# A change to a kernel

A Trainium2 kernel in raw Bass. Each change is traced through the code before it is run; then its result is given, and at the end why.

## The inputs

The reference program's inputs, by name, type and shape:

~~~text
x: int32 [8, 512]
L0_tok_W: float32 [8000, 192]
L0_attn_time_decay: float32 [192]
L0_attn_time_first: float32 [192]
L0_attn_time_mix_k: float32 [1, 1, 192]
L0_attn_time_mix_v: float32 [1, 1, 192]
L0_attn_time_mix_r: float32 [1, 1, 192]
L0_attn_Wk: float32 [192, 192]
L0_attn_Wv: float32 [192, 192]
L0_attn_Wr: float32 [192, 192]
L0_attn_Wo: float32 [192, 192]
L0_ffn_w_router: float32 [4, 192]
L0_ffn_gamma1: float32 [192]
L0_ffn_beta1: float32 [192]
L0_ffn_w1: float32 [1344, 192]
L0_ffn_b1: float32 [1344]
L0_ffn_w2: float32 [384, 960]
L0_ffn_b2: float32 [384]
L1_attn_ln1_w: float32 [192]
L1_attn_ln1_b: float32 [192]
L1_attn_ln2_w: float32 [192]
L1_attn_ln2_b: float32 [192]
L1_attn_in_proj_w: float32 [902, 192]
L1_attn_conv_w: float32 [512, 4]
L1_attn_conv_b: float32 [512]
L1_attn_dt_bias: float32 [6]
L1_attn_A_log: float32 [6]
L1_attn_D_skip: float32 [6]
L1_attn_ssm_norm_w: float32 [384]
L1_attn_out_proj_w: float32 [192, 384]
L1_attn_fc1_w: float32 [768, 192]
L1_attn_fc2_w: float32 [192, 384]
L1_ffn_Wr: float32 [192, 8]
L1_ffn_w1: float32 [8, 192, 768]
L1_ffn_w3: float32 [8, 192, 768]
L1_ffn_w2: float32 [8, 768, 192]
L1_ffn_s1: float32 [192, 768]
L1_ffn_s3: float32 [192, 768]
L1_ffn_s2: float32 [768, 192]
~~~

## The kernel

This version passes the check below. Parts that the changes do not touch are left out, as marked.

~~~python
from contextlib import ExitStack, contextmanager
import concourse.bass as bass
from concourse import mybir
ALU = mybir.AluOpType
ACT = mybir.ActivationFunctionType
F32 = mybir.dt.float32
BF16 = mybir.dt.bfloat16
I32 = mybir.dt.int32
AX_X = mybir.AxisListType.X
P = 128
C = 192
CH = C // 2
B, T = 8, 512
N = B * T
NB = N // P
J = T // P
# ... lines 17 to 56 left out
def setup_constants(kit):
    nc = kit.nc
    sb = tile_maker(nc, kit.ctx)
    kit.h = sb("h", [P, NB, C])
    kit.ident = sb("ident", [P, P])
    kit.ident16 = sb("ident16", [P, P], BF16)
    kit.minus_half = sb("minus_half", [P, 8])
    kit.passed = kit.pool_dma_sem("passed")
    made = kit.sem("const_made")
    with nc.Block() as block:
        @block.gpsimd
        def _(pool):
            pool.memset(kit.ident[:, :], 0.0).then_inc(made, 1)
            pool.memset(kit.ident16[:, :], 0.0).then_inc(made, 1)
            pool.memset(kit.minus_half[:, :], -0.5).then_inc(made, 1)
            pool.wait_ge(made, 3)
            for m in (kit.ident, kit.ident16):
                pool.affine_select(out=m[:, :], in_=m[:, :], compare_op=ALU.not_equal, fill=1.0, base=0,
                                   pattern=[[-1, P]], channel_multiplier=1).then_inc(made, 1)
            pool.wait_ge(made, 5)
def ln_stats(dve, src, stats, mv, var_eps, eps):
# ... lines 78 to 80 left out
    for j in range(J):
        dve.bn_aggr(mv[:, j, :], stats[:, j, :])
    dve.drain()
    return dve.tensor_scalar(var_eps[:, :], mv[:, :, 1], float(eps), None, ALU.add)
def ln_rstd(kit, pool, rstd, var_eps):
    return pool.tensor_tensor(rstd[:, :], var_eps[:, :], kit.minus_half[:, 0:J], ALU.pow)
def ln_apply(dve, out, src, mv, rstd):
    for j in range(J):
        last = dve.tensor_scalar(out[:, j, :], src[:, j, :], mv[:, j, 0:1], rstd[:, j:j + 1],
                                 ALU.subtract, ALU.mult)
    return last
# ... lines 92 to 96 left out
class MoeInputs:
    def __init__(self, sb):
# ... lines 99 to 106 left out
        self.mv = sb("c_mv", [P, J, 2])
# ... lines 108 to 124 left out
def embed_and_route(kit, a, x1, bands, dealt, moe, work, spare):
    nc = kit.nc
    R = B * EXPERTS0
    with kit.phase() as ctx:
        sb, ps = tile_maker(nc, ctx), psum_maker(nc, ctx)
        tokens = sb("tokens", [P, NB], I32)
        tok_f = sb("tok_f", [P, NB])
        in_vocab = sb("in_vocab", [P, NB])
        tok_tmp = sb("tok_tmp", [P, NB])
        row_of = sb("row_of", [P, NB], I32)
        stats = sb("stats", [P, 2, J, 6])
        mv = sb("mv", [P, 2, J, 2])
# ... lines 137 to 152 left out
        first = sb("first", [P, 3])
        mix = sb("mix", [P, 2, 3, 3])
        wm = sb("wm", [P, 3, 3, 2, C])
        wo = sb("wo", [P, 3, C])
        w_router = sb("w_router", [P, 2, EXPERTS0])
        x1T = sb("b_xT", [P, 2, 2, T])
        probs = sb("probs", [P, NB, EXPERTS0])
        peak = sb("peak", [P, NB])
        mass = sb("mass", [P, NB])
        bits = sb("bits", [P, 1], I32)
        cand = sb("b_cand", [P, 3], I32)
        next3 = sb("b_next3", [P, 3], I32)
        three = sb("b_three", [P, QUARTS, 3], I32)
        add = sb("b_add", [P, 1], I32)
        above = sb("b_above", [P, 1])
        reach = sb("b_reach", [P, 3])
        count3 = sb("b_count3", [P, 3])
        count = sb("count", [P, 1])
        room = sb("room", [P, 1])
        ps_w = ps("a_ps_w", [P, BANKS_A, T])
# ... lines 173 to 179 stand in the diff
        taken = qden[:, 1, 0:2 * P].rearrange("p (w t) -> p w t", w=2)
        ones, same, before = (away[:, 0, i * P:(i + 1) * P] for i in range(3))
        repeat = away[0:R, 1, 0:P]
        ps_s = ps_w[:, 0, 0:P]
        ps_b = ps_w[:, 1, 0:2 * J * R].rearrange("p (w j r) -> p w j r", w=2, j=J)
        ps_k = ps_w[:, 2, 0:8]
        ps_same = ps_w[:, 3, 0:P]
        (small_in, w_loaded, rows_ready, folded, zeroed, cleared, var_ready, rstd_ready, xn_ready, w_psum, w_read,
         met, gaps_ready, exps_ready, z_ready, out_psum, h_done, x1_ready, den_ready, logit_psum, logit_read) = kit.sems(
            "a_small_in a_w_loaded a_rows_ready a_folded a_zeroed a_cleared a_var_ready a_rstd_ready a_xn_ready a_w_psum "
            "a_w_read a_met a_gaps_ready a_exps_ready a_z_ready a_out_psum a_h_done a_x1_ready a_den_ready a_logit_psum "
            "a_logit_read")
        three_set, repeat_set, same_psum, same_ready, before_ready, counted, total_ready, ranked, offset_ready = kit.sems(
            "b_three_set b_repeat_set b_same_psum b_same_ready b_before_ready b_counted b_total_ready b_ranked b_offset_ready")
        shifted, exp_ready, probs_ready, score_psum, taken_ready, taken_psum = kit.sems(
            "b_shifted b_exp_ready b_probs_ready b_score_psum b_taken_ready b_taken_psum")
        moe_in, y_var, y_rstd, y_norm, y_scaled = kit.sems("a_moe_in a_y_var a_y_rstd a_y_norm a_y_scaled")
        rows_in = [kit.pool_dma_sem(f"a_rows_in{n}") for n in range(PAIRSEQ)]
        order = front_order()
        place = {key: n for n, key in enumerate(order)}
        block = ctx.enter_context(nc.Block())
        @block.sync
        def _(sp):
# ... lines 203 to 211 left out
            for e in range(E8):
                sp.dma_start(dealt[e * CAP:(e + 1) * CAP, :].rearrange("(p r) c -> p (r c)", p=P), zeros)\
# ... lines 214 to 222 left out
        def _(pool):
            def gather(p):
                for b in range(2 * J * p, 2 * J * (p + 1)):
                    pool.indirect_dma_start(
                        out=kit.h[:, b, :], out_offset=None, in_=a["emb"],
                        in_offset=bass.IndirectOffsetOnAxis(ap=row_of[:, b:b + 1], axis=0)
# ... lines 229 to 269 left out
        def _(dve):
            normed = [0]
            def norm_pair(p, into):
# ... lines 273 to 275 left out
                for u in range(2):
                    s = 2 * p + u
                    ln_stats(dve, kit.h[:, s * J:(s + 1) * J, :], stats[:, u], mv[:, u], var_eps[:, u], 1e-5)\
                        .then_inc(var_ready, 1)
                for u in range(2):
                    s = 2 * p + u
                    dve.wait_ge(rstd_ready, n + u + 1)
                    last = ln_apply(dve, into(u), kit.h[:, s * J:(s + 1) * J, :], mv[:, u], rstd[:, u])
# ... lines 284 to 289 left out
            def norm_sums(p):
                if p == 2:
                    dve.wait_ge(cleared, 16 * E8)
                norm_pair(p, lambda u: x1[:, (2 * p + u) * J:(2 * p + u + 1) * J, :]).then_inc(x1_ready, 1)
# ... lines 294 to 342 left out
            def add_rows(p):
                for u in range(2):
                    s = 2 * p + u
                    blocks = slice(s * J, (s + 1) * J)
                    dve.wait_ge(out_psum, s + 1)
                    dve.tensor_tensor(kit.h[:, blocks, :], kit.h[:, blocks, :], ps_rows[:, u * J:(u + 1) * J, 0:C],
# ... lines 349 to 356 left out
            dve.tensor_scalar(in_vocab[:, :], tok_f[:, :], float(VOCAB), None, ALU.is_lt)
            dve.tensor_scalar(tok_f[:, :], tok_f[:, :], 0.0, float(VOCAB), ALU.max, ALU.min)
            dve.drain()
            dve.tensor_tensor(in_vocab[:, :], in_vocab[:, :], tok_tmp[:, :], ALU.mult)
            dve.tensor_scalar(tok_f[:, :], tok_f[:, :], -float(VOCAB), None, ALU.add)
# ... lines 362 to 364 left out
            dve.tensor_scalar(row_of[:, :], tok_f[:, :], float(VOCAB), None, ALU.add).then_inc(rows_ready, 1)
            dve.memset(zeros, 0.0).then_inc(zeroed, 1)
# ... lines 367 to 383 left out
            for p in range(PAIRSEQ):
# ... lines 385 to 394 left out
                else:
                    ln_stats(dve, x1[:, 0:J, :], moe.stats, moe.mv, moe.var_eps, 1e-6).then_inc(y_var, 1)
                    dve.wait_ge(y_rstd, 1)
                    ln_apply(dve, moe.y[:, :, 0:C], x1[:, 0:J, :], moe.mv, moe.rstd).then_inc(y_norm, 1)
# ... lines 399 to 402 left out
            dve.tensor_copy(repeat.rearrange("p (j r) -> p j r", j=J),
                            kit.ident[0:R, 0:R].unsqueeze(1).broadcast_to([R, J, R])).then_inc(repeat_set, 1)
# ... lines 405 to 433 left out
            def two_bits(q):
                dve.wait_ge(total_ready, q + 1)
                dve.tensor_scalar(reach[:, :], ps_k[:, 4:7], float(CAP0), 0.0, ALU.is_ge, ALU.add, accum_out=above[:, :])
                dve.drain()
                dve.tensor_scalar(add[:, :], above[:, :], float(1 << (TOP_BIT - 1 - 2 * q)), None, ALU.mult)
# ... lines 439 to 452 left out
            dve.tensor_scalar(room[:, :], ps_k[:, 0:1], -1.0, float(CAP0), ALU.mult, ALU.add)
# ... lines 454 to 472 left out
        def _(pe):
# ... lines 474 to 478 left out
            def turned(p):
                pe.wait_ge(xn_ready, p + 1)
                for i in range(3):
                    dst = bank(("x", p, i))
                    for j in range(J):
                        last = pe.transpose(dst[:, j * P:(j + 1) * P], xn[:, j, i * P:(i + 1) * P], kit.ident[:, :])
# ... lines 485 to 534 left out
            def routed(p):
                pe.wait_ge(x1_ready, p + 1)
                for u in range(2):
                    for c in range(2):
                        n, rows = (P, slice(0, P)) if c == 0 else (C - P, slice(P, C))
                        dst = bank(("t", p, u, c))
                        for j in range(J):
                            last = pe.transpose(dst[0:n, j * P:(j + 1) * P], x1[:, (2 * p + u) * J + j, rows], kit.ident[:, :])
# ... lines 543 to 577 left out
            pe.transpose(ps_s, prob_rows[:, :, :, :].rearrange("p j b e -> p (j b e)"), kit.ident[:, :]).then_inc(score_psum, 1)
# ... lines 579 to 587 left out
            for w in range(2):
                last = pe.transpose(ps_b[:, w, :, :].rearrange("p j r -> p (j r)"), taken[:, w, :], kit.ident[:, :])
            last.then_inc(taken_psum, 1)
        @block.scalar
        def _(act):
# ... lines 593 to 595 left out
            def turned(p):
                if p > 1:
                    act.wait_ge(w_psum, place[("r", p - 2, 2)] + 1)
                for i in range(3):
                    act.activation(xT[:, p % 2, i, 1:T + 1], bank(("x", p, i)), ACT.Copy).then_inc(w_read, 1)
            def keys(p, i):
                if p > 0:
                    act.wait_ge(met, p)
                act.activation(kT[:, i, :], bank(("k", p, i)), ACT.Copy).then_inc(w_read, 1)
            def values(p, i):
                if p > 1:
                    act.wait_ge(z_ready, p - 1)
                act.activation(vT[:, p % 2, i, :], bank(("v", p, i)), ACT.Copy).then_inc(w_read, 1)
# ... lines 609 to 625 left out
            def routed(p):
                for u in range(2):
                    if p > 0:
                        act.wait_ge(logit_psum, 2 * (p - 1) + u + 1)
                    for c in range(2):
                        n = P if c == 0 else C - P
                        act.activation(x1T[0:n, u, c, :], bank(("t", p, u, c))[0:n, :], ACT.Copy).then_inc(w_read, 1)
# ... lines 633 to 671 left out
GS = 4 * J
LEAD = GS + 4
# ... lines 674 to 677 left out
def maxima_of(n):
    return [] if n in NO_MAXIMA else [LEAD + BETWEEN + n - sum(m < n for m in NO_MAXIMA)]
# ... lines 680 to 714 left out
def moe_attention_ffn(kit, a, x1, bands, moe, ssm, spread):
    nc = kit.nc
    with kit.phase() as ctx:
        sb, ps = tile_maker(nc, ctx), psum_maker(nc, ctx)
        gamma, beta, w1, w2_mlp, w2_att, b2 = moe.gamma, moe.beta, moe.w1, moe.w2_mlp, moe.w2_att, moe.b2
        stats, mv, var_eps, rstd, y = moe.stats, moe.mv, moe.var_eps, moe.rstd, moe.y
# ... lines 721 to 807 left out
        def _(pool):
            def finish_y(t):
                blocks = slice(t * J, (t + 1) * J)
# ... lines 811 to 818 left out
                for n, (lo, hi) in enumerate(BANDS):
                    pool.tensor_tensor(y[:, :, lo:hi], y[:, :, lo:hi], bc(bands[:, 0, blocks, n], hi - lo), ALU.mult)
                pool.tensor_copy(y[:, :, C], bands[:, 0, blocks, 0]).then_inc(y_ready, 1)
            def finish_h(t):
                blocks = slice(t * J, (t + 1) * J)
                pool.tensor_tensor(kit.h[:, blocks, :], kit.h[:, blocks, :], x1[:, blocks, :], ALU.add)
                pool.wait_ge(o_read, 2 * t + 2)
                for n, (lo, hi) in enumerate(BANDS):
                    pool.tensor_tensor(o[:, :, lo:hi], o[:, :, lo:hi], bc(bands[:, 1, blocks, n], hi - lo), ALU.mult)
                pool.drain()
                pool.tensor_tensor(kit.h[:, blocks, :], kit.h[:, blocks, :], o[:, :, :], ALU.add).then_inc(h_done, 1)
# ... lines 830 to 837 left out
            pool.tensor_tensor(last, last, x1[:, (B - 1) * J:B * J, :], ALU.add).then_inc(x_added, 1)
# ... lines 839 to 841 left out
        def _(dve):
            def norm_stats(t):
                blocks = slice(t * J, (t + 1) * J)
                dve.drain()
                ln_stats(dve, x1[:, blocks, :], stats, mv, var_eps, 1e-6).then_inc(var_ready, 1)
            def norm_apply(t):
                blocks = slice(t * J, (t + 1) * J)
                dve.wait_ge(rstd_ready, t)
                dve.wait_ge(w_psum, filled["y", t - 1, 1])
                ln_apply(dve, y[:, :, 0:C], x1[:, blocks, :], mv, rstd).then_inc(yn_ready, 1)
# ... lines 852 to 907 left out
            def between(t):
                for n in range(LEAD, LEAD + BETWEEN):
                    if n == LEAD + 2:
# ... lines 911 to 965 left out
            for n in range(LEAD + BETWEEN):
# ... lines 967 to 978 left out
            for k in range(2):
                o_copy(B - 1, k)
                two, blocks = slice(2 * k, 2 * k + 2), slice((B - 1) * J + 2 * k, (B - 1) * J + 2 * k + 2)
                for n, (lo, hi) in enumerate(BANDS):
                    dve.tensor_tensor(o[:, two, lo:hi], o[:, two, lo:hi], bc(bands[:, 1, blocks, n], hi - lo), ALU.mult)
# ... lines 984 to 986 left out
                dve.tensor_tensor(kit.h[:, blocks, :], kit.h[:, blocks, :], o[:, two, :], ALU.add)
        @block.tensor
        def _(pe):
# ... lines 990 to 992 left out
            def y_transpose(t, c):
# ... lines 994 to 996 left out
                for j in range(J):
                    last = pe.transpose(bank(key)[0:CH + c, j * P:(j + 1) * P], y[:, j, c * CH:(c + 1) * CH + c],
                                        kit.ident[:, :])
# ... lines 1000 to 1030 left out
            def max_transpose(t, g):
# ... lines 1032 to 1034 left out
                pe.transpose(bank(key)[0:4 * J, 0:P], neg_max[:, 4 * g:4 * g + 4, :], kit.ident[:, :])\
# ... lines 1036 to 1056 left out
            def att_transpose(t, g):
# ... lines 1058 to 1060 left out
                for j in range(J):
                    last = pe.transpose(bank(key)[:, j * P:(j + 1) * P], att[:, u, j * P:(j + 1) * P], kit.ident[:, :])
                last.then_inc(w_psum, 1)
            def xa_transpose(t, c):
# ... lines 1065 to 1067 left out
                for j in range(J):
                    last = pe.transpose(bank(key)[0:CH, j * P:(j + 1) * P], xa[:, j, c * CH:(c + 1) * CH],
                                        kit.ident[:, :])
# ... lines 1071 to 1088 left out
            def between(t):
                first = iter(range(LEAD, LEAD + BETWEEN))
# ... lines 1091 to 1150 left out
            for n in range(LEAD + BETWEEN):
# ... lines 1152 to 1166 left out
        def _(act):
            def y_copy(t, c):
                key = ("y", t, c)
                act.wait_ge(w_psum, filled[key])
                act.activation(yT[0:CH + c, c, :], bank(key)[0:CH + c, :], ACT.Copy).then_inc(w_by_act, 1)
# ... lines 1172 to 1175 left out
            def xa_copy(t, c):
                key = ("xa", t, c)
                act.wait_ge(w_psum, filled[key])
                act.activation(xaT[:, c, :], bank(key)[0:CH, :], ACT.Copy).then_inc(w_by_act, 1)
            def att_copy(t, g):
# ... lines 1181 to 1184 left out
                act.activation(att[:, (t * G3 + g) % 2, :], ps_a[:, :], ACT.Copy).then_inc(a_read, 1)
# ... lines 1186 to 1230 left out
        last, first = t >= 0, t + 1 < B
# ... lines 1232 to 1254 left out
class SsmInputs:
# ... lines 1256 to 1270 left out
    def norm_sums(self, dve, rows):
        for j in range(J):
            dve.bn_stats(self.stats1[:, j, :], rows[:, j, :])
# ... lines 1274 to 1282 left out
    def norm_rows(self, dve, rows, xm):
        for dst, k in ((self.y, 1), (xm, 0)):
            for j in range(J):
                dve.tensor_scalar(dst[:, j, 0:C], rows[:, j, :], self.mv1[:, j, 0:1], self.rstd1[:, k, j:j + 1],
# ... lines 1287 to 1294 left out
def state_space_block(kit, a, ssm):
    nc = kit.nc
    with kit.phase() as ctx:
# ... lines 1298 to 1354 left out
        (loaded, made, sel_ready, tables, picks, a_exp, w_scaled, w_psum, y_psum, c_moved, v1_ready, r1_ready, y_ready, abs_ready, e_ready, u_ready,
# ... lines 1356 to 1386 left out
        def _(pool):
# ... lines 1388 to 1390 left out
            def make():
                pool.memset(ones[:, :], 1.0).then_inc(made, 1)
                pool.memset(after16[:, :, :], 0.0).then_inc(made, 1)
                pool.wait_ge(made, 2)
                pool.affine_select(out=upto[:, :], in_=ones[:, :], compare_op=ALU.is_ge, fill=0.0, base=0,
                                   pattern=[[1, P]], channel_multiplier=-1).then_inc(made, 1)
                pool.affine_select(out=past[:, :], in_=ones[:, :], compare_op=ALU.is_ge, fill=0.0, base=-1,
                                   pattern=[[-1, P]], channel_multiplier=1).then_inc(made, 1)
                pool.affine_select(out=after16[:, :, :], in_=after16[:, :, :], compare_op=ALU.is_ge, fill=LOWEST_LOG,
                                   base=0, pattern=[[0, 4], [1, P]], channel_multiplier=-1).then_inc(made, 1)
# ... lines 1401 to 1421 left out
        def _(dve):
# ... lines 1423 to 1543 left out
            def apply_2(t):
                dve.wait_ge(r2_ready, t + 1)
                ln_apply(dve, y2[:, :, 0:C], x2, mv2, rstd2)
# ... lines 1547 to 1634 left out
        def _(pe):
# ... lines 1636 to 1642 left out
            def turn_rows(k, t, c):
# ... lines 1644 to 1650 left out
                for j in range(J):
                    last = pe.transpose(bank(key)[:, j * P:(j + 1) * P], src[:, j, c * P:(c + 1) * P], kit.ident[:, :])
# ... lines 1653 to 1659 left out
            def projections(*keys):
                for n, key in enumerate(keys):
# ... lines 1662 to 1671 left out
                    else:
                        w, col, rows = weights(key)
                        pe.matmul(bank(key), w[half, 1, col:col + P], rows[half, 1, :], start=True, stop=False)
                for key in keys:
# ... lines 1676 to 1679 left out
                    else:
                        w, col, rows = weights(key)
                        last = pe.matmul(bank(key), w[:, 0, col:col + P], rows[:, 0, :], start=False, stop=True)
                    last.then_inc(w_psum, 1)
            def running_sums(t):
                key = ("sums", t, 0)
                pe.wait_ge(log_ready, t + 1)
                if t == 0:
                    pe.wait_ge(made, 5)
# ... lines 1689 to 1719 left out
            def turn_x(t, j):
# ... lines 1721 to 1724 left out
                for m in range(KD):
                    last = pe.transpose(bank(key)[:, m * P:(m + 1) * P], conv[:, t % 2, m, j * P:(j + 1) * P],
                                        kit.ident[:, :])
                last.then_inc(w_psum, 1)
            def turn_b(t):
                key = ("bt", t, 0)
                free(key)
                for j in range(J):
                    last = pe.transpose(bank(key)[:, j * DS:(j + 1) * DS], conv[0:DS, t % 2, 3, j * P:(j + 1) * P],
                                        kit.ident[0:DS, 0:DS])
# ... lines 1735 to 1777 left out
            def turn_gated(t, j):
# ... lines 1779 to 1782 left out
                for m in range(KD):
                    last = pe.transpose(bank(key)[:, m * P:(m + 1) * P], yy[:, m, j * P:(j + 1) * P], kit.ident[:, :])
# ... lines 1785 to 1850 left out
        def _(act):
# ... lines 1852 to 1857 left out
            def x_copy(t, i):
# ... lines 1859 to 1864 left out
                act.activation(xin[:, m, TAPS - 1:], bank(key), ACT.Copy)
# ... lines 1866 to 1904 left out
            def cb_copy(t):
# ... lines 1906 to 1909 left out
                act.activation(cb[:, :, :].rearrange("p j n -> p (j n)"), bank(key), ACT.Copy).then_inc(by_act["cb"], 1)
            def b_copy(t):
                key = ("bt", t, 0)
                act.wait_ge(w_psum, place[key] + 1)
                act.activation(b_tm[:, :, :].rearrange("p j n -> p (j n)"), bank(key)[:, 0:J * DS], ACT.Copy)\
# ... lines 1915 to 1954 left out
                    for m in range(KD):
                        gate_silu(t, m)
                if t + 2 < B:
                    affine("y", t + 2, 0)
                    affine("y", t + 2, 1)
            act.activation(neg_a[:, :], neg_a[:, :], ACT.Exp).then_inc(a_exp, 1)
            affine("y", 0, 0)
            affine("y", 0, 1)
            act.wait_ge(sel_ready, 1)
            act.activation(unpick[:, :, :], bc(sel[:, :], P), ACT.Copy, scale=-1.0).then_inc(tables, 1)
            act.activation(pick_half[:, :, :], bc(sel[:, :], HP), ACT.Copy).then_inc(tables, 1)
            for t in range(-1, B):
                turn(t)
E8 = 8
INNER = 4 * C
IT = INNER // P
CAP = 1280
SLOTS = E8 * CAP
NOWHERE = float(1 << 20)
LO = P // E8
# ... lines 1975 to 1981 stand in the diff
TILES = E8 * CHUNKS
IP = IT // 2
FR = IT + 2
def past(eng, sem, n):
    if n > 0:
        eng.wait_ge(sem, n)
def experts_tower(kit, a, dealt, out, out_rows):
    nc = kit.nc
    with kit.phase() as ctx:
        sb, ps = tile_maker(nc, ctx), psum_maker(nc, ctx)
        V = [P, NB, E8]
        x1 = sb("e_x1", [P, NB, CX])
        xT = sb("e_xT", [P, B, 2, T])
        wr = sb("wr", [P, 2, E8])
        s13 = sb("e_s13", [P, 3, INNER])
        s2 = sb("e_s2", [P, IT, C])
        stats = sb("e_stats", [P, 2, J, 6])
        mv = sb("e_mv", [P, 2, J, 2])
        var_eps = sb("e_var_eps", [P, 2, J])
        rstd = sb("e_rstd", [P, 2, J])
        gate = sb("e_gate", [P, 2, T])
        f = sb("e_f", [P, FR, T])
        tag = sb("r_tag", [P, NB], I32)
        weight = sb("weight", [P, 2, NB])
        slot = sb("slot", [P, 2, NB], I32)
# ... lines 2007 to 2010 left out
        peak = sb("r_peak", [P, 2, NB])
        mass = sb("r_mass", [P, NB])
        slot_f = sb("slot_f", [P, 2, NB])
        rows = sb("r_rows", [P, 2, P])
# ... lines 2015 to 2020 left out
        before = sb("before", [P, P])
# ... lines 2022 to 2029 left out
        add = sb("r_add", [P, 1], I32)
# ... lines 2031 to 2038 left out
        xe = sb("m_x", [P, 2, CB, CX])
        xeT = sb("m_xT", [P, 2, 2, CT])
        w_of = sb("m_w_of", [P, 2, CB])
        row_of = sb("m_row_of", [P, 2, CB], I32)
# ... lines 2043 to 2047 left out
        ps_t = ps_ts[:, 0, :].rearrange("p (c n) -> p c n", c=2)
# ... lines 2049 to 2052 left out
        fe = f[:, :, :].rearrange("p m n -> p (m n)")[:, 0:2 * IT * CT].rearrange("p (k m n) -> p k m n", k=2, m=IT)
        gate_e = gate[:, :, :].rearrange("p b (k n) -> p b k n", k=2)
        ps_te = ps_ts[:, 0, :].rearrange("p (c n) -> p c n", c=2)
# ... lines 2056 to 2058 left out
        wr_in, s_in, var_ready, rstd_ready, xn_ready, dup_ready, xT_psum, xT_ready, logit_psum = kit.sems(
            "e_wr_in e_s_in e_var_ready e_rstd_ready e_xn_ready e_dup_ready e_xT_psum e_xT_ready e_logit_psum")
        g_psum, g_ready, u_psum, f_ready, o_psum, h_done, out_set = kit.sems(
            "e_g_psum e_g_ready e_u_psum e_f_ready e_o_psum e_h_done e_out_set")
        made, made_f, same_psum, same_ready, before_ready, shifted, exp_ready = kit.sems(
            "r_made r_made_f r_same_psum r_same_ready r_before_ready r_shifted r_exp_ready")
        score_ready, rows_psum, counted, total_ready, more_counted, more_total, slots_ready, slots_psum = kit.sems(
            "r_score_ready r_rows_psum r_counted r_total_ready r_more_counted r_more_total r_slots_ready r_slots_psum")
        slot_ready, w1_ready = kit.sems("r_slot_ready r_w1_ready")
        scattered = kit.pool_dma_sem("s_scattered")
        w_in = [kit.sem(f"m_w_in{u}") for u in range(2)]
        x_in = [kit.sem(f"m_x_in{k}") for k in range(2)]
        stored = kit.pool_dma_sem("m_stored")
        meta_ready, xeT_psum, xeT_ready, ge_psum, ge_ready, ue_psum, fe_ready, oe_psum, oe_ready, oe_free = kit.sems(
            "m_meta_ready m_xT_psum m_xT_ready m_g_psum m_g_ready m_u_psum m_f_ready m_o_psum m_o_ready m_o_free")
        block = ctx.enter_context(nc.Block())
        @block.sync
        def _(sp):
            def load_expert(e):
                for dst, src in ((w13e, a["w13e"]), (w2e, a["w2e"])):
                    sp.dma_start(dst[:, e % 2], src[e]).then_inc(w_in[e % 2], 16)
            sp.dma_start(wr[:, :, :], a["wr"]).then_inc(wr_in, 16)
            for dst, src in ((s13[:, :, :], a["s13"]), (s2[:, :, :], a["s2"])):
                sp.dma_start(dst, src).then_inc(s_in, 16)
# ... lines 2083 to 2089 stand in the diff
                sp.dma_start(out[:, blocks, :], kit.h[:, blocks, :]).then_inc(out_set, 16)
            for n in range(1, TILES):
# ... lines 2092 to 2099 stand in the diff
        @block.gpsimd
        def _(pool):
            def root(s):
                pool.wait_ge(var_ready, s + 1)
                past(pool, xn_ready, s - 1)
                ln_rstd(kit, pool, rstd[:, s % 2, :], var_eps[:, s % 2, :]).then_inc(rstd_ready, 1)
            root(0)
            pool.memset(hotT[:, :], 0.0).then_inc(made, 1)
            for e in range(E8):
                pool.memset(order[:, e:e + 1], float(E8 - e))
            root(1)
            pool.wait_ge(made, 1)
            pool.affine_select(out=hotT[:, :].rearrange("e (b f) -> e b f", f=E8),
                               in_=hotT[:, :].rearrange("e (b f) -> e b f", f=E8), compare_op=ALU.not_equal,
                               fill=1.0, base=0, pattern=[[0, LO], [-1, E8]], channel_multiplier=1)
            pool.memset(ones[:, :], 1.0)
            pool.iota(first_i[:, :], pattern=[[0, 1]], base=-1, channel_multiplier=CAP).then_inc(made, 1)
            root(2)
            for q in range(QUARTS):
                for n in range(3):
                    last = pool.memset(three[:, q, n:n + 1], (n + 1) << (TOP_BIT - 1 - 2 * q))
                if q == 7:
                    root(3)
            last.then_inc(made, 1)
            root(4)
# ... lines 2125 to 2131 stand in the diff
                               pattern=[[1, P]], channel_multiplier=-1).then_inc(before_ready, 1)
            root(7)
            pool.wait_ge(made, 5)
            pool.wait_ge(dup_ready, B)
            pool.wait_ge(slot_ready, 1)
# ... lines 2137 to 2158 stand in the diff
                if n + 1 < TILES:
                    meta(n + 1)
                if n == 0:
                    pool.wait_ge(out_set, B * 16)
                pool.wait_ge(meta_ready, n + 1)
                pool.wait_ge(oe_ready, n + 1)
                kit.apart(pool)
                for r in range(CB):
                    pool.indirect_dma_start(
                        out=out_rows, out_offset=bass.IndirectOffsetOnAxis(ap=row_of[:, n % 2, r:r + 1], axis=0),
                        in_=o[:, n % 2, r, :], in_offset=None, bounds_check=N - 1, oob_is_err=False,
                        compute_op=ALU.add).then_inc(stored, 16)
                pool.wait_ge(stored, (n + 1) * CB * 16)
                pool.sem_inc(oe_free, 1)
        @block.vector
        def _(dve):
            def norm_stats(s):
                dve.drain()
                ln_stats(dve, kit.h[:, s * J:(s + 1) * J, :], stats[:, s % 2], mv[:, s % 2], var_eps[:, s % 2], 1e-5)\
# ... lines 2178 to 2184 stand in the diff
                dve.wait_ge(g_ready, q + 1)
                dve.wait_ge(u_psum, q + 1)
                if m >= 2:
                    past(dve, o_psum, s)
                dve.tensor_tensor(f[:, q % FR, :], ps_u[:, q % 2, :], gate[:, q % 2, :], ALU.mult).then_inc(f_ready, 1)
            def residual(s):
                dve.wait_ge(o_psum, s + 1)
                blocks = slice(s * J, (s + 1) * J)
                dve.tensor_tensor(kit.h[:, blocks, :], kit.h[:, blocks, :], rows_of(ps_o)[:, :, 0:C], ALU.add)\
                   .then_inc(h_done, 1)
            norm_stats(0)
            norm_stats(1)
            norm_apply(0)
            for s in range(1, B):
                if s + 1 < B:
                    norm_stats(s + 1)
                norm_apply(s)
                hidden(s - 1)
                if s == 2:
                    dve.wait_ge(made, 2)
# ... lines 2205 to 2230 left out
                dve.tensor_reduce(mass[:, :], mark8[:, :, :], AX_X, ALU.max)
                dve.drain()
                dve.tensor_tensor(hot[k][:, :, :], mark8[:, :, :], bc(mass[:, :], E8), ALU.is_equal)
                dve.drain()
            dve.wait_ge(made, 3)
            best(0, probs)
            dve.scalar_tensor_tensor(out=probs2[:, :, :], in0=hot[0][:, :, :], scalar=-4.0, in1=probs[:, :, :],
                                     op0=ALU.mult, op1=ALU.add)
            residual(0)
            dve.drain()
            best(1, probs2)
            hidden(8)
            dve.tensor_tensor(mass[:, :], peak[:, 0, :], peak[:, 1, :], ALU.add)
            dve.drain()
            dve.tensor_scalar(mass[:, :], mass[:, :], 1e-9, None, ALU.max)
            dve.drain()
            dve.reciprocal(mass[:, :], mass[:, :])
            dve.drain()
            dve.tensor_tensor(weight[:, :, :], peak[:, :, :], mass[:, :].unsqueeze(1).broadcast_to([P, 2, NB]), ALU.mult)
            dve.drain()
# ... lines 2251 to 2257 stand in the diff
            dve.drain()
            dve.scalar_tensor_tensor(out=score[:, :, :], in0=rank8[:, :, :], scalar=-1.0, in1=score[:, :, :],
                                     op0=ALU.add, op1=ALU.add).then_inc(score_ready, 1)
            dve.memset(bits[:, :], 0)
            dve.tensor_copy(cand[:, :], three[:, 0, :])
            dve.wait_ge(rows_psum, 1)
            dve.tensor_copy(rows[:, :, :], ps_r)
            dve.drain()
            flat = rows[:, :, :].rearrange("p a b -> p (a b)")
            mark_flat = mark[:, :, :].rearrange("p a b -> p (a b)")
            def count_three(q):
                for n in range(3):
                    last = dve.tensor_scalar(mark3[:, n, :], flat, cand[:, n:n + 1].bitcast(F32), 0.0, ALU.is_ge, ALU.add,
                                             accum_out=count3[:, n:n + 1])
                last.then_inc(counted, 1)
                if q + 1 < QUARTS:
                    dve.tensor_tensor(next3[:, :], three[:, q + 1, :], bits[:, :].broadcast_to([P, 3]), ALU.bitwise_or)
            def two_bits(q):
                dve.wait_ge(total_ready, q + 1)
                dve.tensor_scalar(reach[:, :], ps_k[:, 4:7], float(CAP), 0.0, ALU.is_ge, ALU.add, accum_out=above[:, :])
                dve.drain()
                dve.tensor_scalar(add[:, :], above[:, :], float(1 << (TOP_BIT - 1 - 2 * q)), None, ALU.mult)
# ... lines 2280 to 2305 left out
            dve.tensor_scalar(tie[:, :, :], rows[:, :, :], kth, None, ALU.is_equal)
# ... lines 2307 to 2309 left out
            dve.tensor_scalar(room[:, :], ps_k[:, 1:2], -1.0, float(CAP), ALU.mult, ALU.add)
# ... lines 2311 to 2344 left out
                dve.wait_ge(ue_psum, q + 1)
                dve.tensor_tensor(fe[:, n % 2, 2 * i:2 * i + 2, :], ps_ue[i], gate_e[:, q % 2], ALU.mult)\
                   .then_inc(fe_ready, 1)
            def weighted(n):
                dve.wait_ge(oe_psum, n + 1)
                dve.wait_ge(meta_ready, n + 1)
                past(dve, oe_free, n - 1)
                for r in range(CB):
                    last = dve.tensor_scalar(o[:, n % 2, r, :], ps_oe[:, r, 0:C], w_of[:, n % 2, r:r + 1], None,
                                             ALU.mult)
                last.then_inc(oe_ready, 1)
            for n in range(TILES):
                for i in range(IP):
                    times_gate(n, i)
                if n > 0:
                    weighted(n - 1)
            weighted(TILES - 1)
        @block.tensor
        def _(pe):
            def turned(s, half):
                pe.wait_ge(dup_ready, s + 1)
# ... lines 2366 to 2373 stand in the diff
                for j in range(J):
                    n, here = (s * J + j) * E8, slice(j * P, (j + 1) * P)
                    pe.matmul(ps_l[:, n:n + E8], xT[:, s, 0, here], wr[:, 0, :], start=True, stop=False)
                    last = pe.matmul(ps_l[:, n:n + E8], xT[:, s, 1, here], wr[:, 1, :], start=False, stop=True)
                last.then_inc(logit_psum, 1)
            def main(q):
                s, here = q // IT, slice(q % IT * P, (q % IT + 1) * P)
                past(pe, g_ready, q - 1)
                pe.matmul(ps_g[:, q % 2, :], s13[:, 0, here], xT[:, s, 0, :], start=True, stop=False)
                past(pe, f_ready, q - 1)
                pe.matmul(ps_u[:, q % 2, :], s13[:, 1, here], xT[:, s, 0, :], start=True, stop=False)
            def rest(q):
                s, here = q // IT, slice(q % IT * P, (q % IT + 1) * P)
                pe.matmul(ps_g[:, q % 2, :], s13[0:HALF, 2, here], xT[0:HALF, s, 1, :], start=False, stop=True)\
                  .then_inc(g_psum, 1)
                pe.matmul(ps_u[:, q % 2, :], s13[HALF:P, 2, here], xT[HALF:P, s, 1, :], start=False, stop=True)\
                  .then_inc(u_psum, 1)
            def pair(q):
                main(q)
                rest(q)
# ... lines 2394 to 2451 left out
            for hi in range(2):
                last = pe.transpose(ps_r[:, hi, :], score[:, hi * LO:(hi + 1) * LO, :].rearrange("p b e -> p (b e)"),
                                    kit.ident[:, :])
# ... lines 2455 to 2469 left out
                output(2, j)
                total(11 + j)
            pair(20)
            pe.wait_ge(before_ready, 1)
            offsets(1)
            pair(21)
            offsets(2)
            pair(22)
            pe.wait_ge(slots_ready, 1)
            for hi in range(2):
                last = pe.transpose(ps_r[:, hi, :], rank[:, hi, :], kit.ident[:, :])
            last.then_inc(slots_psum, 1)
            pair(23)
            for q in range(24, B * IT):
                if q % 2 == 0:
                    pair(q)
                else:
                    pair_from_rest(q)
                if q % IT == 1:
                    outputs_free(q // IT - 1)
# ... lines 2490 to 2500 stand in the diff
            def row_halves(n):
                u, b = n // CHUNKS % 2, n % 2
                if n % CHUNKS == 0:
                    pe.wait_ge(w_in[u], (n // CHUNKS // 2 + 1) * 32)
                pe.wait_ge(xeT_ready, n + 1)
                past(pe, ge_ready, n * IP)
                past(pe, fe_ready, n * IP)
                for m in range(IT):
                    i, k = m // 2, m % 2
                    pe.matmul(ps_ge[i][:, k, :], w13e[0:HALF, u, 2, part(m)], xeT[0:HALF, b, 1, :],
                              start=k == 0, stop=False, skip_group_check=True)
                    pe.matmul(ps_ue[i][:, k, :], w13e[HALF:P, u, 2, part(m)], xeT[HALF:P, b, 1, :],
                              start=k == 0, stop=False, skip_group_check=True)
            def whole_rows(n, i):
                u, b = n // CHUNKS % 2, n % 2
                for dst, w, done in ((ps_ge[i], 0, ge_psum), (ps_ue[i], 1, ue_psum)):
                    for k in range(2):
                        last = pe.matmul(dst[:, k, :], w13e[:, u, w, part(2 * i + k)], xeT[:, b, 0, :], start=False,
                                         stop=k == 1, skip_group_check=True)
                    last.then_inc(done, 1)
# ... lines 2521 to 2525 left out
                    for m in range(IT):
                        last = pe.matmul(ps_oe[:, r, 0:C], fe[:, b, m, r * P:(r + 1) * P], w2e[:, u, m, :],
                                         start=m == 0, stop=m == IT - 1)
                last.then_inc(oe_psum, 1)
            turned_rows(0)
            outputs_free(B - 1)
            for j in range(J):
                output(B - 1, j)
            pe.wait_ge(h_done, B)
            for n in range(TILES):
                row_halves(n)
                for i in range(IP):
                    whole_rows(n, i)
                if n + 1 < TILES:
                    turned_rows(n + 1)
                if n > 0:
                    outputs(n - 1)
            outputs(TILES - 1)
        @block.scalar
        def _(act):
# ... lines 2546 to 2552 stand in the diff
            def gated(q):
                act.wait_ge(g_psum, q + 1)
                past(act, f_ready, q - 1)
                act.activation(gate[:, q % 2, :], ps_g[:, q % 2, :], ACT.Silu).then_inc(g_ready, 1)
            widened(0)
            x_copy(0, 0)
            x_copy(0, 1)
            for q in range(7):
                widened(q + 1)
                x_copy(q + 1, 0)
                gated(q)
                x_copy(q + 1, 1)
            gated(7)
            act.wait_ge(shifted, 1)
            act.activation(probs[:, :, :], probs[:, :, :], ACT.Exp).then_inc(exp_ready, 1)
            for q in range(8, B * IT):
                gated(q)
            def rows_copy(n):
                act.wait_ge(xeT_psum, n + 1)
                act.activation(xeT[:, n % 2], ps_te, ACT.Copy).then_inc(xeT_ready, 1)
            def gated_pair(n, i):
                q = n * IP + i
                act.wait_ge(ge_psum, q + 1)
                if q < 2:
                    act.wait_ge(f_ready, B * IT)
                past(act, fe_ready, q - 1)
                act.activation(gate_e[:, q % 2], ps_ge[i], ACT.Silu).then_inc(ge_ready, 1)
            rows_copy(0)
            for n in range(TILES):
                for i in range(IP):
                    gated_pair(n, i)
                if n + 1 < TILES:
                    rows_copy(n + 1)
def store_output(kit, out):
    nc = kit.nc
    stored = kit.sem("stored")
    with nc.Block() as block:
        @block.sync
        def _(sp):
            sp.dma_start(out, kit.h[:, :, :]).then_inc(stored, 16)
            sp.wait_ge(stored, 16)
# ... lines 2594 to 2600 stand in the diff
        setup_constants(kit)
        if PHASES > 1:
            ssm = SsmInputs(tile_maker(nc, ctx))
            with ExitStack() as layer:
                sb = tile_maker(nc, layer)
                x1 = sb("x1", [P, NB, C])
                bands = sb("bands", [P, 2, NB, EXPERTS0])
                moe = MoeInputs(sb)
                embed_and_route(kit, a, x1, bands, dealt, moe, ssm.xm, ssm.w_in)
                moe_attention_ffn(kit, a, x1, bands, moe, ssm, spread)
        if PHASES > 2:
            state_space_block(kit, a, ssm)
        if PHASES > 3:
            experts_tower(kit, a, dealt, out, out_rows)
        else:
            store_output(kit, out)
def lay_out(i):
    import numpy as np
    def rows(w):
        w = np.asarray(w)
        return np.ascontiguousarray(w.reshape(2, CH, w.shape[1]).transpose(1, 0, 2))
# ... lines 2622 to 2631 left out
    w1 = np.zeros((CH + 1, 2, MLP + 3 * C), np.float32)
    w1[0:CH] = rows(np.asarray(i["L0_ffn_w1"]).T)
# ... lines 2634 to 2638 left out
    return {
        "x": np.ascontiguousarray(np.asarray(i["x"]).reshape(NB, P).T),
        "emb": np.concatenate([i["L0_tok_W"], np.zeros((1, C), np.float32)]),
# ... lines 2642 to 2646 left out
        "w_router": np.concatenate([np.asarray(i["L0_ffn_w_router"]).T, np.zeros((2 * P - C, EXPERTS0), np.float32)])
# ... lines 2648 to 2665 left out
        "wr": np.concatenate([i["L1_ffn_Wr"], np.zeros((2 * P - C, E8), np.float32)]).reshape(2, P, E8).transpose(1, 0, 2),
# ... lines 2667 to 2672 left out
def kernel(**inputs):
# ... lines 2674 to 2678 left out
    aps = {n[3:]: nc.dram_tensor(n, v.shape, mybir.dt.from_np(v.dtype), kind="ExternalInput").ap()
           for n, v in arrays.items()}
    out = nc.dram_tensor("out", (N, C), F32, kind="ExternalOutput").ap()
# ... lines 2682 to 2684 left out
~~~

## The check

Each version is built for the chip and then run in the instruction-level simulator with its race detector on. The run must end, and the outputs must be finite and agree with the reference within bounds. A version can fail by a data race, a semaphore race, a deadlock, NaN or inf, wrong values, a read of memory that it has not written, or a refusal by the build. The simulator fills memory that was never written with NaN and refuses most reads of bytes that still belong to an earlier tile. The race detector takes semaphore waits and drains, with what follows from them, as order. Queue order serves between TensorE's matmuls and transposes, except in the row-tile case below; on another engine it does not order a compute instruction's write after an earlier compute instruction's read, whatever the distance. It also counts as data races, when nothing orders them, two engines on one PSUM bank and 32-partition quadrant, reads included; two matmuls from different row tiles of one tiling mode into one bank and quadrant; and two Pool instructions in which different Q7 cores both read or both write the same 16 partitions, the cores being counted from each operand's start partition. A wait on an engine's compute instruction covers its earlier compute instructions. Most reads of SBUF or PSUM bytes last written under another tensor's name are refused, padding included.

## Change 1, to the kernel above

~~~diff
--- before.py
+++ after.py
@@ -173,7 +173,7 @@
         ps_o = ps("a_ps_o", [P, 4, T])
         w_raw = vT[:, :, :, :].rearrange("p u i t -> p (u i t)")[:, 0:9 * C].rearrange("p (g o n) -> p g o n", g=3, o=3)
         prob_rows = fresh[:, 0, 0:J * B * EXPERTS0].rearrange("p (j b e) -> p j b e", j=J, b=B)
-        zeros = x1[:, :, :].rearrange("p b c -> p (b c)")[:, NB * C - CAP * CX // P:]
+        zeros = x1[:, :, :].rearrange("p b c -> p (b c)")[:, NB * C - CAP * CD // P:]
         ps_rows = ps_o[:, :, :].rearrange("p a (b n) -> p (a b) n", b=2)
         score, mark, tie, tie_rank = (pnum[:, 0, i * P:(i + 1) * P] for i in range(4))
         mark3 = pnum[:, 1, 0:3 * P].rearrange("p (n t) -> p n t", n=3)
@@ -1975,7 +1975,9 @@
 HALF = P // 2
 CW = C + HALF
 HIDDEN_AT = {0: 10, 1: 11, 2: 12, 3: 13, 7: 14, 8: 15, 9: 16, 10: 17, 11: 18, 12: 19}
-CX = CW + 2
+TAGS = 2
+CD = TAGS + C
+CX = TAGS + CW
 CB = 2
 CT = CB * P
 CHUNKS = CAP // CT
@@ -2083,7 +2085,11 @@
             for e in range(2):
                 load_expert(e)
             sp.wait_ge(scattered, 2 * NB * 16)
-            sp.dma_start(xe[:, 0], dealt[0:CT, :].rearrange("(b p) c -> p b c", p=P)).then_inc(x_in[0], 16)
+            def load_rows(n):
+                rows = dealt[n * CT:(n + 1) * CT, :].rearrange("(b p) c -> p b c", p=P)
+                sp.dma_start(xe[:, n % 2, :, 0:CD], rows).then_inc(x_in[n % 2], 16)
+                sp.dma_start(xe[:, n % 2, :, CD:CX], rows[:, :, TAGS + P:CD]).then_inc(x_in[n % 2], 16)
+            load_rows(0)
             for s in range(B):
                 blocks = slice(s * J, (s + 1) * J)
                 sp.wait_ge(h_done, s + 1)
@@ -2092,8 +2098,7 @@
                 e, k = n // CHUNKS, n % CHUNKS
                 past(sp, xeT_psum, n - 1)
                 past(sp, meta_ready, n - 1)
-                sp.dma_start(xe[:, n % 2], dealt[n * CT:(n + 1) * CT, :].rearrange("(b p) c -> p b c", p=P))\
-                  .then_inc(x_in[n % 2], 16)
+                load_rows(n)
                 if k == 1 and 1 <= e < E8 - 1:
                     sp.wait_ge(oe_psum, e * CHUNKS)
                     load_expert(e + 1)
@@ -2125,7 +2130,7 @@
             pool.iota(tag[:, :], pattern=[[-P, NB]], base=N, channel_multiplier=-1).then_inc(made, 1)
             root(5)
             pool.wait_ge(made, 4)
-            pool.tensor_copy(x1[:, :, CW + 1], tag[:, :]).then_inc(made, 1)
+            pool.tensor_copy(x1[:, :, 1], tag[:, :]).then_inc(made, 1)
             root(6)
             pool.wait_ge(same_ready, 1)
             pool.affine_select(out=before[:, :], in_=same[:, :], compare_op=ALU.is_gt, fill=0.0, base=0,
@@ -2137,22 +2142,22 @@
             kit.apart(pool)
             for k in range(2):
                 if k == 1:
-                    pool.tensor_copy(x1[:, :, CW], weight[:, 1, :]).then_inc(w1_ready, 1)
+                    pool.tensor_copy(x1[:, :, 0], weight[:, 1, :]).then_inc(w1_ready, 1)
                     pool.wait_ge(w1_ready, 1)
                     kit.apart(pool)
                 for b in range(NB):
                     pool.indirect_dma_start(
                         out=dealt, out_offset=bass.IndirectOffsetOnAxis(ap=slot[:, k, b:b + 1], axis=0),
-                        in_=x1[:, b, :], in_offset=None, bounds_check=SLOTS - 1, oob_is_err=False
+                        in_=x1[:, b, 0:CD], in_offset=None, bounds_check=SLOTS - 1, oob_is_err=False
                     ).then_inc(scattered, 16)
-                    if (b + 1) % 4 == 0:
+                    if (b + 1) % 16 == 0:
                         pool.wait_ge(scattered, (k * NB + b + 1) * 16)
             pool.wait_ge(scattered, 2 * NB * 16)
             def meta(n):
-                pool.wait_ge(x_in[n % 2], (n // 2 + 1) * 16)
+                pool.wait_ge(x_in[n % 2], (n // 2 + 1) * 32)
                 past(pool, oe_ready, n - 1)
-                pool.tensor_copy(w_of[:, n % 2, :], xe[:, n % 2, :, CW])
-                pool.tensor_scalar(row_of[:, n % 2, :], xe[:, n % 2, :, CW + 1], -1.0, float(N), ALU.mult, ALU.add)\
+                pool.tensor_copy(w_of[:, n % 2, :], xe[:, n % 2, :, 0])
+                pool.tensor_scalar(row_of[:, n % 2, :], xe[:, n % 2, :, 1], -1.0, float(N), ALU.mult, ALU.add)\
                     .then_inc(meta_ready, 1)
             meta(0)
             for n in range(TILES):
@@ -2178,7 +2183,7 @@
                     .then_inc(var_ready, 1)
             def norm_apply(s):
                 dve.wait_ge(rstd_ready, s + 1)
-                ln_apply(dve, x1[:, s * J:(s + 1) * J, 0:C], kit.h[:, s * J:(s + 1) * J, :], mv[:, s % 2],
+                ln_apply(dve, x1[:, s * J:(s + 1) * J, TAGS:CD], kit.h[:, s * J:(s + 1) * J, :], mv[:, s % 2],
                          rstd[:, s % 2]).then_inc(xn_ready, 1)
             def hidden(q):
                 s, m = q // IT, q % IT
@@ -2251,7 +2256,7 @@
             dve.tensor_tensor(score[:, :, :], hot[0][:, :, :], bc(weight[:, 0, :], E8), ALU.mult)
             dve.tensor_tensor(mark8[:, :, :], hot[1][:, :, :], bc(weight[:, 1, :], E8), ALU.mult)
             dve.tensor_tensor(rank8[:, :, :], hot[0][:, :, :], hot[1][:, :, :], ALU.add)
-            dve.tensor_copy(x1[:, :, CW], weight[:, 0, :])
+            dve.tensor_copy(x1[:, :, 0], weight[:, 0, :])
             hidden(9)
             dve.drain()
             dve.tensor_tensor(score[:, :, :], score[:, :, :], mark8[:, :, :], ALU.add)
@@ -2366,8 +2371,8 @@
                 past(pe, xT_ready, 2 * s + half)
                 for r in range(2):
                     b = s * J + half * 2 + r
-                    pe.transpose(ps_t[:, 0, r * P:(r + 1) * P], x1[:, b, 0:P], kit.ident[:, :])
-                    last = pe.transpose(ps_t[:, 1, r * P:(r + 1) * P], x1[:, b, P:CW], kit.ident[:, :])
+                    pe.transpose(ps_t[:, 0, r * P:(r + 1) * P], x1[:, b, TAGS:TAGS + P], kit.ident[:, :])
+                    last = pe.transpose(ps_t[:, 1, r * P:(r + 1) * P], x1[:, b, TAGS + P:CX], kit.ident[:, :])
                 last.then_inc(xT_psum, 1)
             def router(s):
                 pe.wait_ge(xT_ready, 2 * s + 2)
@@ -2490,11 +2495,11 @@
                     for j in range(J):
                         output(q // IT - 1, j)
             def turned_rows(n):
-                pe.wait_ge(x_in[n % 2], (n // 2 + 1) * 16)
+                pe.wait_ge(x_in[n % 2], (n // 2 + 1) * 32)
                 past(pe, xeT_ready, n)
                 for r in range(CB):
-                    pe.transpose(ps_te[:, 0, r * P:(r + 1) * P], xe[:, n % 2, r, 0:P], kit.ident[:, :])
-                    last = pe.transpose(ps_te[:, 1, r * P:(r + 1) * P], xe[:, n % 2, r, P:CW], kit.ident[:, :])
+                    pe.transpose(ps_te[:, 0, r * P:(r + 1) * P], xe[:, n % 2, r, TAGS:TAGS + P], kit.ident[:, :])
+                    last = pe.transpose(ps_te[:, 1, r * P:(r + 1) * P], xe[:, n % 2, r, TAGS + P:CX], kit.ident[:, :])
                 last.then_inc(xeT_psum, 1)
             def part(m):
                 return slice(m * P, (m + 1) * P)
@@ -2546,7 +2551,7 @@
             def widened(s):
                 blocks = slice(s * J, (s + 1) * J)
                 act.wait_ge(xn_ready, s + 1)
-                act.activation(x1[:, blocks, C:CW], x1[:, blocks, P:C], ACT.Copy).then_inc(dup_ready, 1)
+                act.activation(x1[:, blocks, CD:CX], x1[:, blocks, TAGS + P:CD], ACT.Copy).then_inc(dup_ready, 1)
             def x_copy(s, half):
                 act.wait_ge(xT_psum, 2 * s + half + 1)
                 act.activation(xT[:, s, :, half * 2 * P:(half + 1) * 2 * P], ps_t, ACT.Copy).then_inc(xT_ready, 1)
@@ -2594,7 +2599,7 @@
 PHASES = 4
 def lm_tower(nc, a, out_rows):
     out = out_rows.rearrange("(b p) c -> p b c", p=P)
-    dealt = nc.dram_tensor("dealt", (SLOTS, CX), F32, kind="Internal").ap()
+    dealt = nc.dram_tensor("dealt", (SLOTS, CD), F32, kind="Internal").ap()
     spread = nc.dram_tensor("spread", (G3, P, 3, T), BF16, kind="Internal").ap()
     with ExitStack() as ctx:
         kit = Kit(nc, ctx)
~~~

### Trace

1. The diff, in order.
   - `zeros` narrows from CAP*CX//P to CAP*CD//P.
   - Constants: TAGS=2, CD=194, CX=258 (CW=256, so CX keeps its value).
   - SP: `load_rows(n)` issues two DMAs on `x_in[n % 2]`, into `xe` columns 0:194 and 194:258. It replaces both old loads.
   - Pool: the tag goes to x1 column 1 and the second weight to column 0. The scatter source is 0:CD, and the inner wait comes every 16 blocks rather than every 4.
   - Pool `meta`: waits are multiples of 32, and it reads columns 0 and 1.
   - DVE: `norm_apply` writes TAGS:CD, and the first weight goes to column 0.
   - PE: `turned` and `turned_rows` slices shift by 2, and the wait becomes multiples of 32.
   - ACT: `widened` copies 130:194 to 194:258.
   - DRAM: `dealt` becomes (SLOTS, 194).

2. Zeroing. CAP=1280, so `dealt[e*CAP:(e+1)*CAP, :].rearrange("(p r) c -> p (r c)", p=P)` has r=10 and 10*194=1940 columns. The view `zeros` has 1280*194/128=1940 columns, starting at 6144-1940=4204. The shapes agree. The question is whether x1 writers can touch it before the clears have read it. `norm_sums(1)` writes blocks 8 to 15, up to column 3072, which is below 4204. `norm_sums(2)` writes blocks 16 to 23, columns 3072 to 4608, and first runs `dve.wait_ge(cleared, 16 * E8)`. That wait still precedes the first overlap. The eight clears cover all 10240 rows at the new width.

3. Layout of x1. `e_x1` is [P, 32, 258], unchanged in bytes. `norm_apply` writes 2:194, which is 192 columns and matches kit.h rows of 192. `widened` reads 130:194, channels 128 to 191, and writes 194:258; both are 64 wide. In `turned` the first slice is 2:130 and the second 130:258, each 128 wide. The second holds channels 128 to 191 followed by their copy, as the old P:CW did. The lower and upper 64 partitions of xT[..1..] therefore keep the contents that the `rest` matmuls use. Column starts 8 bytes into the row are aligned for fp32.

4. Do the tag columns race with the main columns? PE reads 2:258, ACT reads and writes 130:258, DVE writes 2:194, and the Pool tag writes only column 1. The byte sets are disjoint. `tag` is an I32 tile copied to fp32 by Pool, with values from N down to 1, all exact. Its write is the fifth increment of `made`, and `pool.wait_ge(made, 5)` stands before the scatters. Column 0 is written by DVE from weight[:, 0, :] and consumed after `pool.wait_ge(slot_ready, 1)`. The producing slot_ready line is not printed, but the copy keeps its place ahead of the two adds that finish the score, on which the slots depend, so the wait covers it.

5. Scatter reads. `x1[:, b, 0:CD]` needs columns 0, 1 and 2:194 written. `dup_ready >= B` means ACT finished `widened(7)`, which itself waited on `xn_ready >= 8`; thus all rows 2:194 are written. No unwritten byte is in the source. The destination row is 194 wide, equal to the source, and the index is on axis 0 with bound SLOTS-1.

6. Wait spacing. NB=32. At k=0 waits fall at b=15 (256) and b=31 (512). Then k=1 overwrites column 0: could a k=0 scatter still be reading it? The wait for 512 at b=31 is the full total of 32 DMAs at 16 each, so all have landed. The copy then increments w1_ready, Pool waits for it, and the scatters start. Waits follow at 768 and 1024, and 1024 again after the loop. Every wait equals the sum of everything issued so far, so no partial count can satisfy it although several DMAs share one semaphore.

7. Do 16 scatters in flight conflict in `dealt`, where 4 did before? Each (token, choice) slot comes from a rank within an expert, so kept slots are distinct; dropped ones are out of range and skipped by `oob_is_err=False`. The slot arithmetic is partly left out, but the diff does not alter it. As for descriptor space, the Trainium skill names a 16 KiB-per-partition carveout with rings in two groups of 16 partitions: 256 KiB per ring group, 16384 descriptors of 16 bytes. Sixteen scatters of 128 one-run rows make about 2048 data descriptors per side plus completions. That fits by a wide margin.

8. `load_rows(0)`: CT=256, and `rows` is [128, 2, 194]. The first DMA targets xe[:, 0, :, 0:194]. The second takes rows[:, :, 130:194], 64 columns, into 194:258, 64 columns. The destinations are disjoint and both only read `dealt`. SP first waits scattered >= 1024. The 256-byte runs are under the skill's 512-byte line-rate figure, which it pairs with read-modify-write at the DMA. The two destinations still name no common byte, which is what the check compares.

9. Counts on x_in. Tile 0: 32 on x_in[0]; tile 1: 32 on x_in[1]; tile 2: 64 on x_in[0], with consumers waiting (2//2+1)*32=64. Middle tile 20: 11*32=352 after eleven loads. Last tile 39: 20*32=640 on x_in[1] after twenty loads. `meta` and `turned_rows` both use these values. Can increments of tile n+2 fill a wait for tile n? SP runs `past(sp, xeT_psum, n - 1)` and `past(sp, meta_ready, n - 1)` before `load_rows(n)`. For n=2 both must be at least 1, so PE and Pool have passed their waits of 32. Within one tile, 32 requires both DMAs in full. The same two waits order both new writes after the old reads of the slot. No cycle arises: tile 39 needs only tiles up to 37 transposed and decoded.

10. Tile reads. `meta` reads columns 0 and 1, filled by the first DMA. For an untouched slot the row is zero, giving row_of = N = 4096, above N-1, so the add is skipped. A real tag t gives N-t, the token row. The PE slices 2:130 and 130:258 are covered by the two DMAs together, under the name `xe`. Pool touches only SBUF here, so no engine rule changes.

11. Weighing. No fault was found. The riskiest new access is the PE read of xe[..., 130:258], which two concurrent DMAs now fill; `pe.wait_ge(x_in[n % 2], (n // 2 + 1) * 32)` closes it. Next is the thinner scatter wait before the rewrite of column 0, closed by the wait of 512 at b=31. The residual risk lies in unprinted lines such as `kit.apart`. The forecast is a pass.

Verdict before the run: it passes the check (chance of passing: 88 in 100).

### Result

The version passed the check. It also gave the right result on a Trainium2 chip.

## Why change 1 passed

A near version deadlocked:

~~~text
DeadlockException: Deadlock detected!
simulate(): machine quiescent with 25 timeline(s) still parked — deadlock:
  core 0 I-1982: parked on SemWait { wait: SyncWait { sync_type: semaphore, id: 162, ant_name: Some("c_mxT_ready"), wait_mode: sem_ge_imm, wait_value: Some(1), wait_reg: None }, receive_overhead_ns: 0 }
  core 0 I-2407: parked on SemWait { wait: SyncWait { sync_type: semaphore, id: 151, ant_name: Some("c_var_ready"), wait_mode: sem_ge_imm, wait_value: Some(2), wait_reg: None }, receive_overhead_ns: 35 }
[cut]
~~~

From that version to this one (the hunks that bear on the fault; 5 others are left out):

~~~diff
--- before.py
+++ after.py
@@ -2089,5 +2089,5 @@
                 rows = dealt[n * CT:(n + 1) * CT, :].rearrange("(b p) c -> p b c", p=P)
                 sp.dma_start(xe[:, n % 2, :, 0:CD], rows).then_inc(x_in[n % 2], 16)
-                sp.dma_start(xe[:, n % 2, :, CD:CX], rows[:, :, LEAD + P:CD]).then_inc(x_in[n % 2], 16)
+                sp.dma_start(xe[:, n % 2, :, CD:CX], rows[:, :, TAGS + P:CD]).then_inc(x_in[n % 2], 16)
             load_rows(0)
             for s in range(B):
~~~

The easiest thing to break here is the name of the new column offset. The module already has `LEAD = GS + 4`; with J = 4 and `GS = 4 * J` that is 20. `moe_attention_ffn` reads it when it is called, in `range(LEAD, LEAD + BETWEEN)`, `if n == LEAD + 2:` and `for n in range(LEAD + BETWEEN):`; the printed lines have the two ranges on both DVE and PE, and the `if` on DVE. `maxima_of` reads it too.

The near version wrote `LEAD = 2` further down the module. The whole module is executed before `kernel` runs, so the attention phase, which the change never meant to touch, took its schedule from 2 instead of 20. The message agrees. The parked waits are on `c_mxT_ready` and `c_var_ready`, and the `c_` prefix is that of `c_mv` in `MoeInputs`, not the `e_`, `r_` or `m_` of the experts tower. Which steps then waited on each other is only likely, because most of that schedule is left out.

`TAGS = 2` keeps the same value under a name that no printed line uses otherwise, so LEAD stays 20. The other differing lines only follow the rename. The rule is Python's late lookup of module globals, and it comes from the code. The tower's own edits hold by `(n // 2 + 1) * 32` for two loads per tile and by the wait for 512 before column 0 is rewritten.

The trace in hindsight. The forecast was right. Steps 6 and 9 decided it: the scatter waits of 256, 512, 768 and 1024, and the `x_in` counts of 32, 352 and 640, all recount correctly with CHUNKS = 5 and TILES = 40. The trace has a gap: step 1 lists TAGS and CD as constants, but no step asks whether a new module name is already in use, which is where the near version failed. Step 4 rests on the unprinted `slot_ready` line and step 7 on slot arithmetic partly left out. The result settles both doubts for this run, and the one about `kit.apart` in step 11 too. The chip run also gave the right result with the 256-byte runs of step 8.

To carry over. When a change adds a module-level constant to a long kernel file, search for that name in functions of other phases: they read it when called, so a later rebinding alters their schedule, however early they are defined.
